# A change to a kernel

A Trainium2 kernel in raw Bass for eight cores. Each change is traced through the code before it is run; then its result is given, and at the end why.

## The inputs

From the reference program:

~~~python
kernel_name = 'mk_conv_preact_d2_conv_nhwc192_0cebe4'
~~~

The reference program's inputs, by name, type and shape, before any split over the cores:

~~~text
x: float32 [64, 56, 56, 192]
L0_conv_qkv_w: float32 [192, 576]
L0_conv_qkv_b: float32 [576]
L0_conv_proj_w: float32 [192, 192]
L0_conv_proj_b: float32 [192]
L0_conv_rel_table: float32 [169, 6]
L1_conv_w: float32 [3, 3, 1, 192]
L1_conv_b: float32 [192]
~~~

## The kernel

This version passes the check below. Parts that the changes do not touch are left out, as marked.

~~~python
import concourse.bass as bass
from concourse import mybir
from contextlib import ExitStack
CORES = 8
BATCH, HH, WW, CH = 64, 56, 56, 192
IMAGES = BATCH // CORES
WS, SHIFT, HEADS = 7, 3, 6
HD = CH // HEADS
STRIPS = HH // WS
WIN = WW // WS
L = WS * WS
TOK = WIN * L
PIX = HH * WW
ALL = IMAGES * STRIPS
MAIN = 128
TAIL = CH - MAIN
WP = 64
WN = 50
# ... lines 19 to 25 stand in the diff
MAIN_ROWS = 59
HALF = 28
TAIL_ROWS = 31
TAPS = (4, 0, 1, 2, 3, 5, 6, 7, 8)
MAIN_DRAIN, TAIL_DRAIN = 6, 2
CONSTS = 11
MAIN_STEP, TAIL_STEP = WS, 8
STEPS = STRIPS // 2
# ... lines 34 to 36 left out
def swin_conv_kernel(nc, x, wqkv, vecs, bias, mask, gavg, convw, ident_d, y_main, y_tail):
    f32, f32r = mybir.dt.float32, mybir.dt.float32r
    ALU, ACT, AX = mybir.AluOpType, mybir.ActivationFunctionType, mybir.AxisListType
    ctx = ExitStack()
    with ctx:
        def sb(name, shape, dt=f32):
            return ctx.enter_context(nc.sbuf_tensor(name, shape, dt))
        def sem(name):
            return ctx.enter_context(nc.semaphore(name))
        XS = PIX
        Xm = sb("Xm", [128, NX * XS])
        Xt = sb("Xt", [128, NX * XS // 2])
        x1m = sb("x1m", [128, 2 * MAIN_ROWS * XW])
# ... lines 50 to 56 stand in the diff
        qt = sb("qt", [TAIL, 2, TOK])
        kt = sb("kt", [TAIL, 2, TOK])
        V = sb("V", [128, 3, PAIRS, CH])
        sT = sb("sT", [128, UNITS, TOK])
# ... lines 61 to 63 left out
        P = sb("P", [128, 2, UNITS * WIN * 64])
# ... lines 65 to 72 left out
        NW = 3 * CH
        NWP = NW + CH + TAIL
        wf = P[:, :, :].rearrange("p a b -> p (a b)")[:, 0:NWP]
        wm = sb("wm", [128, NW + CH + TAIL])
        wth = sb("wth", [128, NW + CH + TAIL], f32r)
        wtl = sb("wtl", [128, NW + CH + TAIL], f32r)
        vec = sb("vec", [128, 12])
        zeros = sb("zeros", [128, 2 * MAIN_ROWS])
        BM = sb("BM", [128, 2, UNITS, TOK])
        G = sb("G", [128, 2, 256])
        cw = sb("cw", [128, 2, 9])
# ... lines 84 to 89 stand in the diff
        wsum = sb("wsum", [128, 2])
        st1 = sb("st1", [128, 2, STRIPS, 6])
        st2 = sb("st2", [128, 2, STRIPS + 1, 6])
# ... lines 93 to 102 stand in the diff
        weff = sb("weff", [128, 2, 2, 9])
        b2 = sb("b2", [128, 2, 2])
        def bank(name, n=1):
            return ctx.enter_context(nc.psum_tensor(name, [128, n, 512], f32))
        psS, psC, psO, psR = bank("psS", 3), bank("psC"), bank("psO", 2), bank("psR", 2)
        ST0 = 400
        x_loaded = sem("x_loaded")
        consts = sem("consts")
# ... lines 111 to 114 left out
        pool_ready = sem("pool_ready")
        w_high = sem("w_high")
        w_low = sem("w_low")
        bias_parts = sem("bias_parts")
        bias_ready = sem("bias_ready")
# ... lines 120 to 128 left out
        normed = sem("normed")
        high = sem("high")
        low_t = sem("low_t")
        qk_done = sem("qk_done")
        v_done = sem("v_done")
        qk_out = sem("qk_out")
        v_out = sem("v_out")
        s_done = sem("s_done")
        group_scored = sem("group_scored")
        biased = sem("biased")
# ... lines 139 to 145 left out
        pt_out = sem("pt_out")
        av_done = sem("av_done")
        o_high = sem("o_high")
        o_low = sem("o_low")
# ... lines 150 to 158 stand in the diff
        prods = sem("prods")
# ... lines 160 to 166 stand in the diff
                return 0
            if strip > last:
                strip, part = last, per
            return strip * per + part
        def tok(v):
            return v.rearrange("p (w t) -> p w t", t=WP)[:, :, 0:L]
        def wt(v):
            return v.rearrange("p (w t) -> p w t", t=L)
        def xmain(n, r):
            return Xm[:, bass.ds((n % NX) * XS + r * TOK, TOK)]
        def xtail(n, r, p0=None, p1=None):
            p = 0 if r < STRIPS // 2 else 64
            p0, p1 = (p, p + 64) if p0 is None else (p0, p1)
            return Xt[p0:p1, bass.ds((n % NX) * (XS // 2) + r % (STRIPS // 2) * TOK, TOK)]
# ... lines 181 to 183 left out
        def x1main(n, r0, nr, c0, ncol):
            return grid(x1m, 0, 128, (n % 2) * (MAIN_ROWS * XW), MAIN_ROWS, r0, nr, c0, ncol)
        def x1tail(n, p0, p1, r0, nr, c0, ncol):
            return grid(x1t, p0, p1, (n % 2) * (TAIL_ROWS * XW), TAIL_ROWS, r0, nr, c0, ncol)
# ... lines 188 to 192 left out
        def stage(t_img, r, lag):
            k = r - lag
            return t_img + k // STRIPS, k % STRIPS
        def live(n, r):
            return 0 <= n < IMAGES
        def streamed(n, r, until):
            return live(n, r) and not (n == IMAGES - 1 and r >= until)
# ... lines 200 to 205 left out
        def step(n, r):
            return n * STEPS + r // 2
        LAST_STEP = IMAGES * STEPS - 1
        def closes(n, r):
            return r == STRIPS - 1 and live(n, r)
        def place(n, r, k):
            return (5 * gidx(n, r) + k) % 2
        def gidx(n, r):
            return n * STRIPS + r
# ... lines 215 to 221 stand in the diff
            base = drain_at + sum(d[2] for d in drain_list[:k]) * WW
            return Xm[:, base:base + drain_list[k][2] * WW]
# ... lines 224 to 233 left out
        def _(sp):
            half, quarter = PIX // 2, 4 * TOK
            sp.dma_start(Xm[:, 0:quarter], x[0, 0:128, 0:quarter]).then_inc(x_first[0], 16)
            for p0, c0 in ((0, 0), (64, half)):
                sp.dma_start(Xt[p0:p0 + 64, 0:half], x[0, 128:192, c0:c0 + half]).then_inc(x_first[1], 16)
# ... lines 239 to 245 stand in the diff
                        sp.wait_ge(x_loaded, 48 * (m - 1))
                    sp.wait_ge(resid, upto(4, gidx(m - NX, STRIPS - 1), 4))
                    load(m)
                cn, cr = stage(n, r, LAG_CONV)
                if streamed(cn, cr, MAIN_DRAIN):
                    sp.wait_ge(conv_m, 8 * (gidx(cn, cr) + 1))
# ... lines 252 to 254 left out
                if cr % 2 and streamed(cn, cr, 2 * TAIL_DRAIN):
                    q = cr // 2
                    sp.wait_ge(conv_p, 8 * (step(cn, cr) + 1))
# ... lines 258 to 276 left out
        def _(pe):
# ... lines 278 to 347 left out
            def qk(n, r, j):
# ... lines 349 to 356 left out
                mixed(psR[:, place(n, r, j), 0:WIN * WN], slice(128 * j, 128 * j + 128), even(xn[:, r % 2, :]),
                      even(xts[:, r % 2, :]), True).then_inc(qk_done, 1)
# ... lines 359 to 362 left out
            def values(n, r, i):
                g = gidx(n, r)
                pe.wait_ge(qk_out, upto(4, g, 2 * i + 2))
                for pr in range(2):
                    p = 2 * i + pr
                    last = mixed(psR[:, place(n, r, 3 + i), pr * CH:pr * CH + CH], slice(2 * CH, 3 * CH),
                                 windows(xn[:, r % 2, :], p), windows(xts[:, r % 2, :], p), False)
                last.then_inc(v_done, 1)
            def project(n, r, tl):
                g = gidx(n, r)
                if tl == 0:
                    pe.wait_ge(o_high, upto(2, g, 2))
# ... lines 375 to 393 stand in the diff
                e1, e2 = stage(n, r, LAG_PROJ + 1), stage(n, r, LAG_PROJ + 2)
                if (n, r) == (-1, STRIPS - 1):
                    fold()
# ... lines 397 to 409 stand in the diff
                    project(*e, 0)
                    project(*e, 1)
# ... lines 412 to 416 left out
                    qk(*b, 1)
                if live(*o):
# ... lines 419 to 444 stand in the diff
            last_image = IMAGES - 1
            pe.wait_ge(fixed, FIX * IMAGES)
# ... lines 447 to 453 stand in the diff
                for i, tap in enumerate(TAPS):
                    if k == 0:
# ... lines 456 to 460 left out
                    done = mm(out[:, 0:rows * WW], diagonal(is_tail, tap), v, start=(i == 0), stop=(i == 8))
                done.then_inc(drain_conv, 1)
        @block.scalar
        def _(act):
            A = nc.scalar.activation
            act.dma_start(G[:, :, :], gavg).then_inc(groups_loaded, 16)
            for dst, src in ((vec[:, :], vecs), (wm[:, :], wqkv[0:128, :]),
                             (wf[0:64, :], wqkv[128:192, :]), (wf[64:128, :], wqkv[128:192, :]),
                             (b0[0:64, :, :], bias[0:64, 0:UNITS, :]), (b0[64:128, :, :], bias[64:128, UNITS:HEADS, :]),
                             (mk[:, :, 0, :], mask[:, :, 0, :]), (mk[0:64, :, 1, :], mask[64:128, :, 1, :]),
# ... lines 471 to 498 stand in the diff
                g = gidx(n, r)
                act.wait_ge(qk_done, upto(3, g, j + 1))
                if j == 0:
                    act.wait_ge(s_done, upto(3, g - 2, 3))
                if j == 0:
                    A(wt(qm[:, r % 2, :]), win50(psR[:, place(n, r, j), 0:WIN * WN]), ACT.Identity, scale=SCALE,
                      bias=bq[:, 0:1]).then_inc(qk_out, 1)
                elif j == 1:
                    A(wt(km[:, r % 2, :]), win50(psR[:, place(n, r, j), 0:WIN * WN]), ACT.Identity, bias=vk[:, 0:1]).then_inc(qk_out, 1)
                else:
                    A(wt(qt[:, r % 2, :]), win50(psR[0:64, place(n, r, j), 0:WIN * WN]), ACT.Identity, scale=SCALE,
                      bias=bq[0:64, 1:2]).then_inc(qk_out, 1)
                    A(wt(kt[:, r % 2, :]), win50(psR[64:128, place(n, r, j), 0:WIN * WN]), ACT.Identity,
                      bias=vec[64:128, 3:4]).then_inc(qk_out, 1)
# ... lines 513 to 519 left out
            def exponentials(n, r, u):
                g = gidx(n, r)
                act.wait_ge(centred, upto(3, g, u + 1))
                dst = P[:, r % 2, u * WIN * 64:(u + 1) * WIN * 64].rearrange("p (w j) -> p w j", j=64)[:, :, 0:L]
                A(dst, sT[:, u, :].rearrange("p (w j) -> p w j", j=L), ACT.Exp).then_inc(exped, 1)
# ... lines 525 to 547 left out
            def products(n, r, share):
                q, g = r // 2, step(n, r)
                def shifted(tap):
                    return x1tail(n, 0, 128, TAIL_STEP * q + tap // 3, tail_rows(q), tap % 3, WW)
                if share == 0 and q == 0:
                    act.wait_ge(fixed, FIX * (n + 1))
                if share == 0:
                    if g >= 2:
                        act.wait_ge(stored_t[q % 2], 16 * (g // 2))
                    A(yt[:, q % 2, 0:tail_rows(q) * WW].rearrange("p (a b) -> p a b", b=WW), shifted(TAPS[0]),
                      ACT.Identity, scale=weff[:, n % 2, 1, TAPS[0]:TAPS[0] + 1], bias=b2[:, n % 2, 1:2]).then_inc(prods, 1)
                for i in (2 * share, 2 * share + 1):
                    if 8 * g + i >= RING:
                        act.wait_ge(conv_p, 8 * g + i - RING + 1)
                    tap = TAPS[1 + i]
                    A(product(q, i).rearrange("p (a b) -> p a b", b=WW), shifted(tap),
# ... lines 564 to 606 stand in the diff
                    evacuate_o(*o, 0)
# ... lines 608 to 615 stand in the diff
            for k, (is_tail, _, rows, out) in enumerate(drain_list):
                act.wait_ge(drain_conv, k + 1)
                A(drain_y(k), out[:, 0:rows * WW], ACT.Identity,
                  bias=b2[:, (IMAGES - 1) % 2, int(is_tail):int(is_tail) + 1]).then_inc(drain_out, 1)
        @block.gpsimd
        def _(pool):
            TT = nc.gpsimd.tensor_tensor
            for buf in (xn[:, :, :], xts[:, :, :].bitcast(f32)):
                spare = buf.rearrange("p b (w t) -> p (b w) t", t=WP)[:, :, L:WP]
                nc.gpsimd.memset(spare, 0.0)
# ... lines 626 to 631 stand in the diff
                for row in range(2):
                    for u in range(UNITS):
                        TT(BM[:, row, u, 0:TOK - L].rearrange("p (w j) -> p w j", j=L),
                           b0[:, u, :].unsqueeze(1).to_broadcast([128, WIN - 1, L]),
                           mk[:, row, 0, :].unsqueeze(1).to_broadcast([128, WIN - 1, L]), ALU.add)
                    last = TT(BM[:, row, :, TOK - L:TOK], b0[:, :, :],
                              mk[:, row, 1, :].unsqueeze(1).to_broadcast([128, UNITS, L]), ALU.add)
                last.then_inc(bias_table, 1)
                pool.wait_ge(w_low, 1)
                pool.wait_ge(folded, 1)
                for b in range(2):
                    last = nc.gpsimd.memset(P[:, b, :].rearrange("p (s j) -> p s j", j=64)[:, :, L:64], 0.0)
                last.then_inc(p_clear, 1)
            def per_window(v):
                return v.unsqueeze(2).to_broadcast([128, WIN, L])
            def centre(n, r, u):
# ... lines 648 to 650 left out
                TT(v, v, per_window(mx[:, u, :]), ALU.subtract).then_inc(centred, 1)
            def normalise(n, r, u):
                g = gidx(n, r)
                pool.wait_ge(recip, upto(3, g, u + 1))
                v = P[:, r % 2, u * WIN * 64:(u + 1) * WIN * 64].rearrange("p (w j) -> p w j", j=64)[:, :, 0:L]
                TT(v, v, per_window(rc[:, u, :]), ALU.mult).then_inc(probs, 1)
            def low_tail(n, r):
                g = gidx(n, r)
# ... lines 659 to 665 stand in the diff
                acc = yt[:, q % 2, 0:tail_rows(q) * WW]
                for i in (2 * share, 2 * share + 1):
                    pool.wait_ge(prods, 9 * g + i + 2)
# ... lines 669 to 707 stand in the diff
        @block.vector
        def _(dve):
            v_ = nc.vector
            v_.memset(zeros[:, :], 0.0)
            v_.memset(psS[:, :, 0:WIN * L], 0.0).then_inc(psum_clear, 1)
            dve.wait_ge(psum_clear, 1)
            def setup():
                dve.wait_ge(pool_ready, 1)
# ... lines 716 to 722 stand in the diff
                dve.wait_ge(bias_parts, 1)
                v_.tensor_tensor(bpc[:, :], bp[:, :], vcv, ALU.add).then_inc(bias_ready, 1)
            def x_statistics(n, r):
                g = gidx(n, r)
                if n == 0 and r in (0, STRIPS // 2):
                    dve.wait_ge(x_first[r // 2], 16)
                    if r == 0:
                        dve.wait_ge(x_first[1], 32)
                if r == 0:
# ... lines 732 to 738 stand in the diff
                v_.bn_stats(st1[:, 0, r, :], xmain(n, r)).then_inc(x_stats, 1 if r < STRIPS // 2 else 2)
            def add_bias(n, r, u):
                g = gidx(n, r)
# ... lines 742 to 744 left out
                v_.tensor_tensor(sT[:, u, :], psS[:, u, 0:TOK], BM[:, int(r == STRIPS - 1), u, :],
                                 ALU.add).then_inc(biased, 1)
            def maxima(n, r, u):
                g = gidx(n, r)
                dve.wait_ge(biased, upto(3, g, u + 1))
                v_.reduce_max(mx[:, u, :], sT[:, u, :].rearrange("p (w j) -> p w j", j=L), AX.X).then_inc(maxed, 1)
            def sums(n, r, u):
# ... lines 752 to 754 left out
                v_.reduce_sum(sm[:, u, :], src, AX.X).then_inc(summed, 1)
# ... lines 756 to 760 left out
            def o_lows(n, r):
                g = gidx(n, r)
                dve.wait_ge(o_high, upto(2, g, 2))
                v_.tensor_tensor(by_pair(ots[64:128, :]), attended(1), by_pair(ots[0:64, :].bitcast(f32)),
                                 ALU.subtract).then_inc(o_low, 1)
            def residual(n, r, tl):
                g = gidx(n, r)
# ... lines 768 to 774 stand in the diff
                    return v.rearrange("p (w a b) -> p w a b", a=WS, b=WS)[:, :, a0:a1, :]
                def rows(v):
                    return v.rearrange("p a (w b) -> p w a b", b=WS)
                def part(tile_, a0, a1):
                    if tile_ == 0:
                        dst = x1main(n, 1 + r0 + a0 + (a0 >= cut), a1 - a0, 4, WW)
                        src, xin = psO[:, 0, 0:TOK], xmain(n, r)
                    else:
                        up = r < STRIPS // 2
                        row = 1 + r0 + a0 + (a0 >= cut) - (0 if up else HALF)
                        dst = x1tail(n, 0 if up else 64, 64 if up else 128, row, a1 - a0, 4, WW)
                        src, xin = psO[0:64, 1, 0:TOK], xtail(n, r)
                    return v_.tensor_tensor(rows(dst), win(src, a0, a1), win(xin, a0, a1), ALU.add)
                if cut < WS:
                    part(tl, 0, cut).then_inc(resid, 1)
                    part(tl, cut, WS).then_inc(resid, 1)
                else:
                    part(tl, 0, WS).then_inc(resid, 2)
# ... lines 793 to 799 stand in the diff
                row = 1 + r0 - (HALF if p0 else 0)
                rr = r % (STRIPS // 2)
                for a0, a1, more in [(0, 4, 0), (4, WS, 1)] if pad else [(0, WS, 0)]:
                    i1 = v_.bn_stats(st2[:, 0, r + more, :], x1main(n, 1 + r0 + a0 + more, a1 - a0, 4, WW))
                for a0, a1, more in [(0, 4, 0), (4, WS, 1)] if rr == 3 else [(0, WS, 0)]:
                    i2 = v_.bn_stats(st2[p0:p0 + 64, 1, rr + more, :],
                                     x1tail(n, p0, p0 + 64, row + a0 + (more if pad else 0), a1 - a0, 4, WW))
# ... lines 807 to 879 stand in the diff
                tap = TAPS[i]
                v = x1main(n, MAIN_STEP * r + tap // 3, main_rows(r), tap % 3, WW)
                out = acc
                if i == 1:
                    dve.wait_ge(conv_start, g + 1)
                else:
                    dve.wait_ge(conv_m, 8 * g + i - 1)
                if i == 8:
                    out = ym[:, r % 2, 0:main_rows(r) * WW].rearrange("p (a b) -> p a b", b=WW)
                    if g >= 2:
                        dve.wait_ge(stored[r % 2], 16 * (g // 2))
                v_.scalar_tensor_tensor(out=out, in0=v, scalar=weff[:, n % 2, 0, tap:tap + 1], in1=acc,
# ... lines 892 to 899 stand in the diff
                    setup_projection()
                conv = streamed(*c, MAIN_DRAIN)
# ... lines 902 to 912 left out
                if live(*s):
                    add_bias(*s, 2)
# ... lines 915 to 924 stand in the diff
                    sums(*s, 0)
                if conv:
                    convolve(*c, 3)
# ... lines 928 to 938 left out
                if conv:
# ... lines 940 to 970 stand in the diff
            schedule(slot)
_SHAPES = [(IMAGES, 128, MAIN_ROWS * WW - 2 * WW), (IMAGES, 128, (TAIL_ROWS - 2) * WW)]
# ... lines 973 to 993 left out
    cw = _np.asarray(L1_conv_w).reshape(9, CH)
# ... lines 995 to 999 left out
    bias = _np.zeros((128, HEADS, L), f)
# ... lines 1001 to 1031 left out
    tail = _np.concatenate([yt[:, 1, :, 26:], yt[:, 0, :, :28], yt[:, 1, :, :25]], axis=2)
    y = _np.concatenate([main, tail], axis=1).transpose(0, 2, 3, 1)
    return _np.ascontiguousarray(y)
~~~

## The check

Each version is built for the chip and then run in the instruction-level simulator with its race detector on. The run must end, and the outputs must be finite and agree with the reference within bounds. A version can fail by a data race, a semaphore race, a deadlock, NaN or inf, wrong values, a read of memory that it has not written, or a refusal by the build. The simulator fills memory that was never written with NaN and refuses most reads of bytes that still belong to an earlier tile.

## Change 1, to the kernel above

~~~diff
--- before.py
+++ after.py
@@ -19,7 +19,7 @@
 NX = 3
 GROUP = CH // 32
 EPS = 1e-5
-LAG_STATS, LAG_NORM, LAG_SCORES, LAG_OUT, LAG_PROJ, LAG_CONV, LAG_TAIL = -10, -1, 1, 2, 3, 12, 13
+LAG_STATS, LAG_NORM, LAG_SCORES, LAG_OUT, LAG_PROJ, LAG_CONV, LAG_TAIL = -11, -1, 1, 2, 3, 14, 14
 UNITS = HEADS // 2
 PAIRS = WIN // 2
 XW = 60
@@ -50,7 +50,7 @@
         x1t = sb("x1t", [128, 2 * TAIL_ROWS * XW])
         XN = WIN * WP
         xn = sb("xn", [128, 2, XN])
-        nt = sb("nt", [TAIL, TOK])
+        nt = sb("nt", [TAIL, 2, TOK])
         xts = sb("xts", [128, 2, XN], f32r)
         qm = sb("qm", [128, 2, TOK])
         km = sb("km", [128, 2, TOK])
@@ -84,6 +84,8 @@
         tick = sb("tick", [128, 3])
         ident = sb("ident", [128, 128])
         half = sb("half", [128, 2])
+        ones = sb("ones", [128, 2])
+        eps = sb("eps", [128, 2])
         bp = sb("bp", [128, 2])
         bq = sb("bq", [128, 2])
         bpc = sb("bpc", [128, 2])
@@ -93,10 +95,10 @@
         mv = sb("mv", [128, 2, 2, 2])
         dv = sb("dv", [128, 2, 2])
         t2 = sb("t2", [128, 2, 2])
-        gme = sb("gme", [128, 2, 2])
+        avg = sb("avg", [128, 2, 2, 2])
         gve = sb("gve", [128, 2, 2])
-        rs = sb("rs", [128, 2, 2])
-        nb1 = sb("nb1", [128, 2])
+        rs = sb("rs", [128, 2, 2, 2])
+        nb1 = sb("nb1", [128, 2, 2])
         mfill = sb("mfill", [128, 2])
         ms = sb("ms", [128, 2])
         mw = sb("mw", [128, 2])
@@ -150,9 +152,10 @@
         proj_done = sem("proj_done")
         resid = sem("resid")
         x1_stats = sem("x1_stats")
+        gathered = [sem("gathered1"), sem("gathered2")]
+        averaged = [sem("averaged1"), sem("averaged2")]
+        taken = [sem("taken1"), sem("taken2")]
         gn = [sem("gn1"), sem("gn2")]
-        gn_pe = [sem("gn1_pe"), sem("gn2_pe")]
-        gn_pow = [sem("gn1_pow"), sem("gn2_pow")]
         fixed = sem("fixed")
         conv_m = sem("conv_m")
         conv_start = sem("conv_start")
@@ -160,7 +163,7 @@
         conv_p = sem("conv_p")
         stored = [sem("stored0"), sem("stored1")]
         stored_t = [sem("stored_t0"), sem("stored_t1")]
-        GN_DVE = [9, 15]
+        GN, GATHER = [6, 11], [3, 4]
         FIX = 12
         def upto(per, strip, part, last=ALL - 1):
             if strip < 0:
@@ -215,7 +218,7 @@
         def parts(first, end, banks):
             return [(r, min(8, end - r), bank) for r, bank in zip(range(first, end, 8), banks)]
         drain_main = parts(MAIN_DRAIN * MAIN_STEP, MAIN_ROWS - 2, [psS[:, 1, :], psS[:, 2, :], psR[:, 1, :]])
-        drain_tail = parts(TAIL_DRAIN * TAIL_STEP, TAIL_ROWS - 2, [psR[:, 0, :], psC[:, 0, :]])
+        drain_tail = parts(TAIL_DRAIN * TAIL_STEP, TAIL_ROWS - 2, [psR[:, 0, :], psO[:, 0, :]])
         drain_list = [(False, *d) for d in drain_main] + [(True, *d) for d in drain_tail]
         diag_at, drain_at = (IMAGES - 3) % NX * XS, (IMAGES - 2) % NX * XS
         def drain_y(k):
@@ -239,7 +242,7 @@
             sp.dma_start(Xm[:, quarter:PIX], x[0, 0:128, quarter:PIX]).then_inc(x_first[2], 16)
             def slot(n, r):
                 m = n + 2
-                if r == 3 and 1 <= m < IMAGES:
+                if r == 2 and 1 <= m < IMAGES:
                     if m == 1:
                         sp.wait_ge(consts, 16 * CONSTS)
                     else:
@@ -375,19 +378,20 @@
                     pe.wait_ge(o_low, upto(1, g, 1))
                 c0 = NW + 128 * tl
                 mixed(psO[:, tl, 0:TOK], slice(c0, c0 + 128), om[:, :], ots[:, :], True).then_inc(proj_done, 1)
-            def averages(k, n, i, s, o):
+            def averages(k, n, i, b):
                 src = t2[:, k, :] if i else mv[:, k, :, 0]
-                pe.wait_ge(gn[k], upto(GN_DVE[k], n, (3 + k, 7 + k)[i], IMAGES - 1))
-                if live(*s):
-                    pe.wait_ge(biased, upto(3, gidx(*s), 3))
-                if i and live(*o):
-                    pe.wait_ge(pt_out, upto(3, gidx(*o), 3))
+                if i:
+                    pe.wait_ge(gn[k], upto(GN[k], n, 3, IMAGES - 1))
+                else:
+                    pe.wait_ge(gathered[k], upto(GATHER[k], n, GATHER[k], IMAGES - 1))
+                pe.wait_ge(v_out, upto(2, gidx(*b) - 1, 2))
+                pe.wait_ge(qk_out, upto(4, gidx(*b), 1))
                 for tl in range(2):
                     c0 = ST0 + 8 * k + 4 * i + tl
-                    p = psS[:, 2, c0:c0 + 1]
+                    p = psR[:, place(*b, 2), c0:c0 + 1]
                     mm(p, G[:, 0, 128 * tl:128 * tl + 128], src[:, 0:1], start=True, stop=False)
                     last = mm(p, G[:, 1, 128 * tl:128 * tl + 128], src[:, 1:2], start=False, stop=True)
-                last.then_inc(gn_pe[k], 1)
+                last.then_inc(averaged[k], 1)
             def slot(n, r):
                 s, o, e, b = stage(n, r, LAG_SCORES), stage(n, r, LAG_OUT), stage(n, r, LAG_PROJ), (n, r)
                 a1, a2 = stage(n, r, LAG_STATS + 1), stage(n, r, LAG_STATS + 2)
@@ -397,13 +401,9 @@
                 if (n, r) == (0, 0):
                     pe.wait_ge(w_low, 1)
                     pe.wait_ge(pool_ready, 1)
-                    pe.wait_ge(bias_ready, 2)
+                    pe.wait_ge(bias_ready, 3)
                 if (n, r) == (0, LAG_OUT):
                     pe.wait_ge(p_clear, 1)
-                if closes(*a2):
-                    pe.wait_ge(gn[0], upto(GN_DVE[0], a2[0], 8, IMAGES - 1))
-                if closes(*e2):
-                    pe.wait_ge(gn[1], upto(GN_DVE[1], e2[0], 9, IMAGES - 1))
                 if live(*s):
                     scores(*s)
                 if live(*e):
@@ -419,26 +419,22 @@
                     attend(*o, 0)
                     transpose_probs(*o, 1)
                 if closes(*e1):
-                    averages(1, e1[0], 0, s, o)
+                    averages(1, e1[0], 0, b)
+                if closes(*e2):
+                    averages(1, e2[0], 1, b)
                 if closes(*a1):
-                    averages(0, a1[0], 0, s, o)
+                    averages(0, a1[0], 0, b)
+                if closes(*a2):
+                    averages(0, a2[0], 1, b)
                 if live(*b):
                     qk(*b, 2)
                 if live(*o):
                     attend(*o, 1)
-                    if closes(*e1):
-                        pe.wait_ge(gn[1], upto(GN_DVE[1], e1[0], 6, IMAGES - 1))
-                    if closes(*a1):
-                        pe.wait_ge(gn[0], upto(GN_DVE[0], a1[0], 5, IMAGES - 1))
                     transpose_probs(*o, 2)
                 if live(*b):
                     values(*b, 0)
                 if live(*o):
                     attend(*o, 2)
-                if closes(*e1):
-                    averages(1, e1[0], 1, s, o)
-                if closes(*a1):
-                    averages(0, a1[0], 1, s, o)
                 if live(*b):
                     values(*b, 1)
             schedule(slot)
@@ -447,7 +443,7 @@
             pe.wait_ge(v_out, 2 * ALL)
             pe.wait_ge(pt_out, 3 * ALL)
             pe.wait_ge(resid, 4 * ALL)
-            pe.wait_ge(conv_m, 8 * ((IMAGES - 1) * STRIPS + MAIN_DRAIN))
+            pe.wait_ge(taken[1], 2 * IMAGES)
             for k, (is_tail, row, rows, out) in enumerate(drain_list):
                 if k == len(drain_main):
                     pe.wait_ge(diag_tail, 9)
@@ -471,28 +467,36 @@
                              (mk[64:128, :, 1, :], mask[64:128, :, 1, :]), (cw[:, :, :], convw),
                              (ident[:, :], ident_d)):
                 act.dma_start(dst, src).then_inc(consts, 16)
-            act.wait_ge(consts, 16 * CONSTS)
-            A(wth[:, :], wf, ACT.Copy).then_inc(w_high, 1)
+            def split_weights():
+                act.wait_ge(consts, 16 * CONSTS)
+                A(wth[:, :], wf, ACT.Copy).then_inc(w_high, 1)
+            def take_averages(k, n, i, b):
+                if live(*b):
+                    act.wait_ge(qk_done, upto(3, gidx(*b), 3))
+                act.wait_ge(averaged[k], upto(2, n, i + 1, IMAGES - 1))
+                act.wait_ge(gn[k], upto(GN[k], n - 1, GN[k], IMAGES - 1))
+                c0 = ST0 + 8 * k + 4 * i
+                A(avg[:, k, i, :], psR[:, place(*b, 2), c0:c0 + 2], ACT.Copy, scale=1.0 if i else -1.0).then_inc(taken[k], 1)
             def normalise(n, r, tl):
                 g = gidx(n, r)
                 if r == 0 and tl == 0:
-                    act.wait_ge(gn[0], upto(GN_DVE[0], n, GN_DVE[0], IMAGES - 1))
+                    act.wait_ge(gn[0], upto(GN[0], n, GN[0], IMAGES - 1))
                     if n:
                         act.wait_ge(x_loaded, 48 * n)
                 if tl == 0:
                     act.wait_ge(v_done, upto(2, g - 2, 2))
-                    A(tok(xn[:, r % 2, :]), wt(xmain(n, r)), ACT.Identity, scale=rs[:, 0, 0:1],
-                      bias=nb1[:, 0:1]).then_inc(normed, 1)
+                    A(tok(xn[:, r % 2, :]), wt(xmain(n, r)), ACT.Identity, scale=rs[:, 0, n % 2, 0:1],
+                      bias=nb1[:, n % 2, 0:1]).then_inc(normed, 1)
                     return
-                act.wait_ge(low_t, upto(1, g - 1, 1))
+                act.wait_ge(low_t, upto(1, g - 2, 1))
                 p0 = 0 if r < STRIPS // 2 else 64
-                A(wt(nt[:, :]), wt(xtail(n, r)), ACT.Identity, scale=rs[p0:p0 + 64, 0, 1:2],
-                  bias=nb1[p0:p0 + 64, 1:2]).then_inc(normed, 1)
+                A(wt(nt[:, r % 2, :]), wt(xtail(n, r)), ACT.Identity, scale=rs[p0:p0 + 64, 0, n % 2, 1:2],
+                  bias=nb1[p0:p0 + 64, n % 2, 1:2]).then_inc(normed, 1)
             def split(n, r):
                 g = gidx(n, r)
                 act.wait_ge(normed, upto(2, g, 2))
                 act.wait_ge(v_done, upto(2, g - 2, 2))
-                A(tok(xts[0:64, r % 2, :]), wt(nt[:, :]), ACT.Copy).then_inc(high, 1)
+                A(tok(xts[0:64, r % 2, :]), wt(nt[:, r % 2, :]), ACT.Copy).then_inc(high, 1)
             def win50(v):
                 return v.rearrange("p (w t) -> p w t", t=WN)[:, :, 0:L]
             def evacuate_qk(n, r, j):
@@ -564,43 +568,52 @@
                       ACT.Copy, scale=weff[:, n % 2, 1, tap:tap + 1]).then_inc(prods, 1)
             def slot(n, r):
                 s, o, b, c = stage(n, r, LAG_SCORES), stage(n, r, LAG_OUT), (n, r), stage(n, r, LAG_TAIL)
-                m = stage(n, r, LAG_NORM)
+                m, cm = stage(n, r, LAG_NORM), stage(n, r, LAG_CONV)
+                a1, a2 = stage(n, r, LAG_STATS + 1), stage(n, r, LAG_STATS + 2)
+                e1, e2 = stage(n, r, LAG_PROJ + 1), stage(n, r, LAG_PROJ + 2)
+                if (n, r) == (-1, STRIPS - 2):
+                    split_weights()
                 if (n, r) == (0, 0):
-                    act.wait_ge(bias_ready, 2)
+                    act.wait_ge(bias_ready, 3)
                     act.wait_ge(pool_ready, 1)
                 if c == (IMAGES - 1, 0):
                     main_diagonals()
-                cm = stage(n, r, LAG_CONV)
-                if live(*m):
-                    normalise(*m, 0)
+                tail = streamed(*c, 2 * TAIL_DRAIN)
                 if streamed(*cm, MAIN_DRAIN):
                     first_tap(*cm)
                 if live(*m):
+                    normalise(*m, 0)
                     normalise(*m, 1)
-                if streamed(*c, 2 * TAIL_DRAIN):
-                    products(*c, c[1] % 2 * 2 + 0)
                 if live(*s):
                     exponentials(*s, 0)
+                if live(*m):
+                    split(*m)
                 if live(*b):
                     evacuate_qk(*b, 0)
-                if live(*s):
-                    exponentials(*s, 1)
                 if live(*o):
                     evacuate_pt(*o, 0)
+                if live(*s):
+                    exponentials(*s, 1)
                 if live(*b):
                     evacuate_qk(*b, 1)
-                if live(*s):
-                    exponentials(*s, 2)
                 if live(*o):
                     evacuate_pt(*o, 1)
+                if live(*s):
+                    exponentials(*s, 2)
+                if closes(*e1):
+                    take_averages(1, e1[0], 0, b)
+                if closes(*e2):
+                    take_averages(1, e2[0], 1, b)
+                if closes(*a1):
+                    take_averages(0, a1[0], 0, b)
+                if closes(*a2):
+                    take_averages(0, a2[0], 1, b)
                 if live(*b):
                     evacuate_qk(*b, 2)
                 if live(*o):
                     evacuate_pt(*o, 2)
-                if live(*m):
-                    split(*m)
-                if streamed(*c, 2 * TAIL_DRAIN):
-                    products(*c, c[1] % 2 * 2 + 1)
+                if tail:
+                    products(*c, c[1] % 2 * 2 + 0)
                 if live(*b):
                     evacuate_v(*b, 0)
                 if live(*o):
@@ -608,8 +621,10 @@
                     evacuate_o(*o, 1)
                 if live(*b):
                     evacuate_v(*b, 1)
+                if tail:
+                    products(*c, c[1] % 2 * 2 + 1)
             def main_diagonals():
-                act.wait_ge(gn[1], GN_DVE[1] * IMAGES)
+                act.wait_ge(gn[1], GN[1] * IMAGES)
                 for i, tap in enumerate(TAPS):
                     A(diagonal(False, tap), ident[:, :], ACT.Copy, scale=weff[:, (IMAGES - 1) % 2, 0, tap:tap + 1]).then_inc(diag_main, 1)
             schedule(slot)
@@ -626,6 +641,8 @@
             for b in range(2):
                 nc.gpsimd.memset(x1main(b, 54, 1, 0, XW), 0.0)
                 nc.gpsimd.memset(x1tail(b, 0, 128, 26, 5, 0, XW), 0.0)
+            nc.gpsimd.memset(ones[:, :], 1.0)
+            nc.gpsimd.memset(eps[:, :], EPS)
             nc.gpsimd.memset(half[:, :], -0.5).then_inc(pool_ready, 1)
             def tables():
                 pool.wait_ge(consts, 16 * CONSTS)
@@ -659,7 +676,7 @@
                 if g == 1:
                     pool.wait_ge(p_clear, 1)
                 pool.wait_ge(high, upto(1, g, 1))
-                TT(tok(xts[64:128, r % 2, :]), wt(nt[:, :]), tok(xts[0:64, r % 2, :].bitcast(f32)), ALU.subtract).then_inc(low_t, 1)
+                TT(tok(xts[64:128, r % 2, :]), wt(nt[:, r % 2, :]), tok(xts[0:64, r % 2, :].bitcast(f32)), ALU.subtract).then_inc(low_t, 1)
                 pool.wait_ge(low_t, upto(1, g, 1))
             def add_products(n, r, share):
                 q, g = r // 2, step(n, r)
@@ -669,39 +686,107 @@
                     if i:
                         pool.wait_ge(conv_p, 8 * g + i)
                     TT(acc, acc, product(q, i), ALU.add).then_inc(conv_p, 1)
-            def power(k, n):
-                pool.wait_ge(gn[k], upto(GN_DVE[k], n, 8 + k, IMAGES - 1))
-                if n == 0 and k == 0:
-                    pool.wait_ge(pool_ready, 1)
+            def after(k, n, done):
+                pool.wait_ge(gn[k], upto(GN[k], n, done, IMAGES - 1))
+            def second_moments(k, n):
+                pool.wait_ge(taken[k], upto(2, n, 1, IMAGES - 1))
+                TT(dv[:, k, :], mv[:, k, :, 0], avg[:, k, 0, :], ALU.add).then_inc(gn[k], 1)
+                after(k, n, 1)
+                TT(t2[:, k, :], dv[:, k, :], dv[:, k, :], ALU.mult).then_inc(gn[k], 1)
+                after(k, n, 2)
+                TT(t2[:, k, :], t2[:, k, :], mv[:, k, :, 1], ALU.add).then_inc(gn[k], 1)
+            def inverse_deviations(k, n):
+                pool.wait_ge(pool_ready, 1)
+                pool.wait_ge(taken[k], upto(2, n, 2, IMAGES - 1))
                 if k == 0:
-                    pool.wait_ge(normed, upto(2, gidx(n - 1, STRIPS - 1), 2))
-                TT(rs[:, k, :], gve[:, k, :], half[:, :], ALU.pow).then_inc(gn_pow[k], 1)
-                pool.wait_ge(gn_pow[k], upto(1, n, 1, IMAGES - 1))
+                    pool.wait_ge(normed, upto(2, gidx(n - 2, STRIPS - 1), 2))
+                TT(gve[:, k, :], avg[:, k, 1, :], eps[:, :], ALU.add).then_inc(gn[k], 1)
+                after(k, n, 4)
+                TT(rs[:, k, n % 2, :], gve[:, k, :], half[:, :], ALU.pow).then_inc(gn[k], 1)
+                after(k, n, 5)
+            def input_norm(n):
+                inverse_deviations(0, n)
+                TT(nb1[:, n % 2, :], avg[:, 0, 0, :], rs[:, 0, n % 2, :], ALU.mult).then_inc(gn[0], 1)
+                after(0, n, 6)
+            def conv_weights(n):
+                p = n % 2
+                pool.wait_ge(bias_ready, 3)
+                pool.wait_ge(conv_m, upto(8, gidx(n - 2, STRIPS - 1), 8))
+                pool.wait_ge(prods, upto(9, step(n - 2, STRIPS - 1), 9, LAST_STEP))
+                inverse_deviations(1, n)
+                TT(mfill[:, :], avg[:, 1, 0, :], bp[:, :], ALU.add).then_inc(gn[1], 1)
+                TT(weff[:, p, :, :], cw[:, :, :], rs[:, 1, p, :].unsqueeze(2).to_broadcast([128, 2, 9]), ALU.mult).then_inc(gn[1], 1)
+                after(1, n, 6)
+                TT(ms[:, :], mfill[:, :], rs[:, 1, p, :], ALU.mult).then_inc(gn[1], 1)
+                after(1, n, 7)
+                TT(weff[:, p, :, 4], weff[:, p, :, 4], ones[:, :], ALU.add).then_inc(gn[1], 1)
+                after(1, n, 8)
+                TT(mw[:, :], ms[:, :], wsum[:, :], ALU.mult).then_inc(gn[1], 1)
+                after(1, n, 10)
+                TT(b2[:, p, :], bpc[:, :], mw[:, :], ALU.add).then_inc(gn[1], 1)
+            def pads(n):
+                copy = nc.gpsimd.tensor_copy
+                after(1, n, 11)
+                pool.wait_ge(resid, upto(4, gidx(n, STRIPS - 1), 4))
+                def fill(dst, rows, cols, tl, p0=0):
+                    z = zeros[p0:128, 0:rows * cols].rearrange("p (r c) -> p r c", c=cols)
+                    v = mfill[p0:128, tl:tl + 1].unsqueeze(2).to_broadcast([128 - p0, rows, cols])
+                    TT(dst, z, v, ALU.subtract).then_inc(fixed, 1)
+                def fixes(done):
+                    pool.wait_ge(fixed, upto(FIX, n, done, IMAGES - 1))
+                R, C = MAIN_ROWS, TAIL_ROWS
+                copy(x1main(n, 1, R - 2, 1, 3), x1main(n, 1, R - 2, 57, 3)).then_inc(fixed, 1)
+                copy(x1tail(n, 0, 128, 1, C - 2, 1, 3), x1tail(n, 0, 128, 1, C - 2, 57, 3)).then_inc(fixed, 1)
+                fixes(1)
+                fill(x1main(n, 0, R, 0, XW)[:, :, 0:58:57], R, 2, 0)
+                fixes(2)
+                fill(x1tail(n, 0, 128, 0, C, 0, XW)[:, :, 0:58:57], C, 2, 1)
+                fixes(3)
+                fill(x1main(n, 54, 1, 0, XW), 1, XW, 0)
+                fixes(5)
+                fill(x1tail(n, 64, 128, 26, 1, 0, XW), 1, XW, 1, 64)
+                fixes(6)
+                copy(x1main(n, 0, 1, 0, XW), x1main(n, R - 2, 1, 0, XW)).then_inc(fixed, 1)
+                copy(x1main(n, R - 1, 1, 0, XW), x1main(n, 1, 1, 0, XW)).then_inc(fixed, 1)
+                fixes(8)
+                copy(x1tail(n, 0, 64, 0, 1, 0, XW), x1tail(n, 64, 128, 29, 1, 0, XW)).then_inc(fixed, 1)
+                fixes(9)
+                copy(x1tail(n, 0, 64, 29, 1, 0, XW), x1tail(n, 64, 128, 1, 1, 0, XW)).then_inc(fixed, 1)
+                fixes(10)
+                copy(x1tail(n, 64, 128, 0, 1, 0, XW), x1tail(n, 0, 64, 28, 1, 0, XW)).then_inc(fixed, 1)
+                fixes(11)
+                copy(x1tail(n, 64, 128, 30, 1, 0, XW), x1tail(n, 0, 64, 1, 1, 0, XW)).then_inc(fixed, 1)
+                fixes(12)
             def slot(n, r):
                 s, m, c = stage(n, r, LAG_SCORES), stage(n, r, LAG_NORM), stage(n, r, LAG_TAIL)
-                a1, e1 = stage(n, r, LAG_STATS + 1), stage(n, r, LAG_PROJ + 1)
+                a1, a2 = stage(n, r, LAG_STATS + 1), stage(n, r, LAG_STATS + 2)
+                e1, e2 = stage(n, r, LAG_PROJ + 1), stage(n, r, LAG_PROJ + 2)
+                tail = streamed(*c, 2 * TAIL_DRAIN)
                 if live(*s):
                     centre(*s, 0)
                     centre(*s, 1)
-                if streamed(*c, 2 * TAIL_DRAIN):
+                if tail:
                     add_products(*c, c[1] % 2 * 2 + 0)
                 if live(*s):
                     centre(*s, 2)
                     normalise(*s, 0)
-                if streamed(*c, 2 * TAIL_DRAIN):
-                    add_products(*c, c[1] % 2 * 2 + 1)
-                if live(*s):
                     normalise(*s, 1)
-                if closes(*e1):
-                    power(1, e1[0])
-                if closes(*a1):
-                    power(0, a1[0])
-                if live(*s):
                     normalise(*s, 2)
                 if live(*m):
                     if live(*s):
                         pool.wait_ge(probs, upto(3, gidx(*s), 3))
                     low_tail(*m)
+                if closes(*e1):
+                    second_moments(1, e1[0])
+                if closes(*a1):
+                    second_moments(0, a1[0])
+                if closes(*a2):
+                    input_norm(a2[0])
+                if closes(*e2):
+                    conv_weights(e2[0])
+                    pads(e2[0])
+                if tail:
+                    add_products(*c, c[1] % 2 * 2 + 1)
                 if (n, r) == (-1, STRIPS - 1):
                     tables()
             schedule(slot)
@@ -716,7 +801,7 @@
                 dve.wait_ge(w_high, 1)
                 v_.tensor_tensor(wtl[:, :], wf, wth[:, :].bitcast(f32), ALU.subtract).then_inc(w_low, 1)
                 v_.tensor_scalar(bq[:, :], vq, SCALE, None, ALU.mult).then_inc(bias_ready, 1)
-                v_.reduce_sum(wsum[:, :], cw[:, :, :], AX.X)
+                v_.reduce_sum(wsum[:, :], cw[:, :, :], AX.X).then_inc(bias_ready, 1)
             def setup_projection():
                 dve.wait_ge(folded, 1)
                 v_.tensor_tensor(bp[:, :], psC[:, 0, ST0:ST0 + 2], vpj, ALU.add).then_inc(bias_parts, 1)
@@ -732,7 +817,7 @@
                     dve.wait_ge(ticked, upto(1, n - 1, 1, IMAGES - 1))
                     if n:
                         dve.wait_ge(x_loaded, 48 * n)
-                    dve.wait_ge(gn[0], upto(GN_DVE[0], n - 1, 3, IMAGES - 1))
+                    dve.wait_ge(gathered[0], upto(3, n - 1, 3, IMAGES - 1))
                     v_.tensor_copy(tick[:, 2:3], zeros[:, 0:1]).then_inc(ticked, 1)
                 if r < STRIPS // 2:
                     v_.bn_stats(st1[:, 1, r, :], xtail(n, r, 0, 128)).then_inc(x_stats, 1)
@@ -768,7 +853,7 @@
                 dve.wait_ge(proj_done, upto(2, g, tl + 1))
                 if tl == 0:
                     dve.wait_ge(conv_m, upto(8, gidx(n - 2, min(STRIPS - 1, r + 1)), 8))
-                    dve.wait_ge(prods, upto(9, (n - 2) * STEPS + min(3, 2 + r // 2), 9, LAST_STEP))
+                    dve.wait_ge(prods, upto(9, (n - 2) * STEPS + (1, 1, 2, 3, 3, 3, 3, 3)[r], 9, LAST_STEP))
                 r0 = WS * r
                 cut = 53 - r0 if r == STRIPS - 1 else WS
                 def win(v, a0, a1):
@@ -793,7 +878,7 @@
             def x1_statistics(n, r):
                 dve.wait_ge(resid, upto(4, gidx(n, r), 4))
                 if r == 0:
-                    dve.wait_ge(gn[1], upto(GN_DVE[1], n - 1, 3, IMAGES - 1))
+                    dve.wait_ge(gathered[1], upto(4, n - 1, 3, IMAGES - 1))
                 r0 = WS * r
                 pad = r == STRIPS - 1
                 p0 = 0 if r < STRIPS // 2 else 64
@@ -807,73 +892,17 @@
                 i1.then_inc(x1_stats, 1)
                 i2.then_inc(x1_stats, 1)
             def norm_gather(k, n):
-                dve.wait_ge(gn[k], upto(GN_DVE[k], n - 1, GN_DVE[k], IMAGES - 1))
+                dve.wait_ge(gn[k], upto(GN[k], n - 1, 3, IMAGES - 1))
                 dve.wait_ge((x_stats, x1_stats)[k], upto(2, gidx(n, STRIPS - 1), 2))
-                v_.tensor_copy(tick[:, k:k + 1], zeros[:, 0:1]).then_inc(gn[k], 1)
+                v_.tensor_copy(tick[:, k:k + 1], zeros[:, 0:1]).then_inc(gathered[k], 1)
                 if k == 0:
-                    v_.bn_aggr(mv[:, 0, 0, :], st1[:, 0, :, :]).then_inc(gn[k], 1)
-                    v_.bn_aggr(mv[:, 0, 1, :], st1[:, 1, 0:STRIPS // 2, :]).then_inc(gn[k], 1)
+                    v_.bn_aggr(mv[:, 0, 0, :], st1[:, 0, :, :]).then_inc(gathered[k], 1)
+                    v_.bn_aggr(mv[:, 0, 1, :], st1[:, 1, 0:STRIPS // 2, :]).then_inc(gathered[k], 1)
                 else:
-                    v_.bn_aggr(mv[:, 1, 0, :], st2[:, 0, 0:9, :]).then_inc(gn[k], 1)
-                    v_.bn_aggr(mv[:, 1, 1, :], st2[:, 1, 0:5, :]).then_inc(gn[k], 1)
-                    dve.wait_ge(gn[k], upto(GN_DVE[k], n, 3, IMAGES - 1))
-                    v_.tensor_tensor(mv[:, 1, :, 0], mv[:, 1, :, 0], bp[:, :], ALU.add).then_inc(gn[k], 1)
-            def norm_mean(k, n):
-                c0 = ST0 + 8 * k
-                dve.wait_ge(gn_pe[k], upto(2, n, 1, IMAGES - 1))
-                v_.tensor_tensor(dv[:, k, :], mv[:, k, :, 0], psS[:, 2, c0:c0 + 2], ALU.subtract).then_inc(gn[k], 1)
-                v_.tensor_copy(gme[:, k, :], psS[:, 2, c0:c0 + 2]).then_inc(gn[k], 1)
-                dve.wait_ge(gn[k], upto(GN_DVE[k], n, 4 + k, IMAGES - 1))
-                v_.tensor_tensor(t2[:, k, :], dv[:, k, :], dv[:, k, :], ALU.mult).then_inc(gn[k], 1)
-                dve.wait_ge(gn[k], upto(GN_DVE[k], n, 6 + k, IMAGES - 1))
-                v_.tensor_tensor(t2[:, k, :], t2[:, k, :], mv[:, k, :, 1], ALU.add).then_inc(gn[k], 1)
-            def norm_var(k, n):
-                c0 = ST0 + 8 * k
-                dve.wait_ge(gn_pe[k], upto(2, n, 2, IMAGES - 1))
-                v_.tensor_scalar(gve[:, k, :], psS[:, 2, c0 + 4:c0 + 6], EPS, None, ALU.add).then_inc(gn[k], 1)
-            def norm_finish(k, n):
-                dve.wait_ge(gn_pow[k], upto(1, n, 1, IMAGES - 1))
-                if k == 0:
-                    dve.wait_ge(normed, upto(2, gidx(n - 1, STRIPS - 1), 2))
-                    v_.scalar_tensor_tensor(out=nb1[:, :], in0=gme[:, 0, :], scalar=-1.0,
-                                                 in1=rs[:, 0, :], op0=ALU.mult, op1=ALU.mult).then_inc(gn[k], 1)
-                else:
-                    dve.wait_ge(conv_m, upto(8, gidx(n - 2, STRIPS - 1), 8))
-                    dve.wait_ge(prods, upto(9, step(n - 2, STRIPS - 1), 9, LAST_STEP))
-                    v_.tensor_tensor(mfill[:, :], gme[:, 1, :], bp[:, :], ALU.subtract).then_inc(gn[k], 1)
-                    v_.tensor_tensor(weff[:, n % 2, :, :], cw[:, :, :],
-                                          rs[:, 1, :].unsqueeze(2).to_broadcast([128, 2, 9]), ALU.mult).then_inc(gn[k], 1)
-                    dve.wait_ge(gn[k], upto(GN_DVE[k], n, 10, IMAGES - 1))
-                    v_.tensor_tensor(ms[:, :], mfill[:, :], rs[:, 1, :], ALU.mult).then_inc(gn[k], 1)
-                    dve.wait_ge(gn[k], upto(GN_DVE[k], n, 11, IMAGES - 1))
-                    v_.tensor_scalar(weff[:, n % 2, :, 4], weff[:, n % 2, :, 4], 1.0, None, ALU.add).then_inc(gn[k], 1)
-                    dve.wait_ge(gn[k], upto(GN_DVE[k], n, 12, IMAGES - 1))
-                    v_.tensor_tensor(mw[:, :], ms[:, :], wsum[:, :], ALU.mult).then_inc(gn[k], 1)
-            def pads(n):
-                def fill(dst, rows, cols, tl, p0=0):
-                    z = zeros[p0:128, 0:rows * cols].rearrange("p (r c) -> p r c", c=cols)
-                    v_.tensor_scalar(dst, z, mfill[p0:128, tl:tl + 1], None, ALU.add).then_inc(fixed, 1)
-                R, C = MAIN_ROWS, TAIL_ROWS
-                v_.tensor_copy(x1main(n, 1, R - 2, 1, 3), x1main(n, 1, R - 2, 57, 3)).then_inc(fixed, 1)
-                v_.tensor_copy(x1tail(n, 0, 128, 1, C - 2, 1, 3), x1tail(n, 0, 128, 1, C - 2, 57, 3)).then_inc(fixed, 1)
-                dve.wait_ge(gn[1], upto(GN_DVE[1], n, 14, IMAGES - 1))
-                v_.tensor_tensor(b2[:, n % 2, :], bpc[:, :], mw[:, :], ALU.subtract).then_inc(gn[1], 1)
-                dve.wait_ge(fixed, upto(FIX, n, 1, IMAGES - 1))
-                fill(x1main(n, 0, R, 0, XW)[:, :, 0:58:57], R, 2, 0)
-                dve.wait_ge(fixed, upto(FIX, n, 2, IMAGES - 1))
-                fill(x1tail(n, 0, 128, 0, C, 0, XW)[:, :, 0:58:57], C, 2, 1)
-                dve.wait_ge(fixed, upto(FIX, n, 3, IMAGES - 1))
-                fill(x1main(n, 54, 1, 0, XW), 1, XW, 0)
-                dve.wait_ge(fixed, upto(FIX, n, 4, IMAGES - 1))
-                fill(x1tail(n, 64, 128, 26, 1, 0, XW), 1, XW, 1, 64)
-                dve.wait_ge(fixed, upto(FIX, n, 5, IMAGES - 1))
-                v_.tensor_copy(x1main(n, 0, 1, 0, XW), x1main(n, R - 2, 1, 0, XW)).then_inc(fixed, 1)
-                v_.tensor_copy(x1main(n, R - 1, 1, 0, XW), x1main(n, 1, 1, 0, XW)).then_inc(fixed, 1)
-                dve.wait_ge(fixed, upto(FIX, n, 6, IMAGES - 1))
-                v_.tensor_copy(x1tail(n, 0, 64, 0, 1, 0, XW), x1tail(n, 64, 128, 29, 1, 0, XW)).then_inc(fixed, 1)
-                v_.tensor_copy(x1tail(n, 0, 64, 29, 1, 0, XW), x1tail(n, 64, 128, 1, 1, 0, XW)).then_inc(fixed, 1)
-                v_.tensor_copy(x1tail(n, 64, 128, 0, 1, 0, XW), x1tail(n, 0, 64, 28, 1, 0, XW)).then_inc(fixed, 1)
-                v_.tensor_copy(x1tail(n, 64, 128, 30, 1, 0, XW), x1tail(n, 0, 64, 1, 1, 0, XW)).then_inc(fixed, 1)
+                    v_.bn_aggr(mv[:, 1, 0, :], st2[:, 0, 0:9, :]).then_inc(gathered[k], 1)
+                    v_.bn_aggr(mv[:, 1, 1, :], st2[:, 1, 0:5, :]).then_inc(gathered[k], 1)
+                    dve.wait_ge(gathered[k], upto(4, n, 3, IMAGES - 1))
+                    v_.tensor_tensor(mv[:, 1, :, 0], mv[:, 1, :, 0], bp[:, :], ALU.add).then_inc(gathered[k], 1)
             def convolve(n, r, i):
                 g = gidx(n, r)
                 acc = psC[:, 0, 0:main_rows(r) * WW].rearrange("p (a b) -> p a b", b=WW)
@@ -892,8 +921,7 @@
                                         op0=ALU.mult, op1=ALU.add).then_inc(conv_m, 1)
             def slot(n, r):
                 s, o, e = stage(n, r, LAG_SCORES), stage(n, r, LAG_OUT), stage(n, r, LAG_PROJ)
-                a, a1, e1 = stage(n, r, LAG_STATS), stage(n, r, LAG_STATS + 1), stage(n, r, LAG_PROJ + 1)
-                c = stage(n, r, LAG_CONV)
+                a, c = stage(n, r, LAG_STATS), stage(n, r, LAG_CONV)
                 if (n, r) == (-1, STRIPS - 2):
                     setup()
                 if (n, r) == (-1, STRIPS - 1):
@@ -915,10 +943,6 @@
                     maxima(*s, 2)
                 if conv:
                     convolve(*c, 2)
-                if closes(*e1):
-                    norm_mean(1, e1[0])
-                if closes(*a1):
-                    norm_mean(0, a1[0])
                 if c == (IMAGES - 1, 0):
                     tail_diagonals()
                 if live(*s):
@@ -940,31 +964,24 @@
                     convolve(*c, 5)
                 if live(*s):
                     reciprocals(*s, 2)
-                if closes(*e1):
-                    norm_var(1, e1[0])
-                if closes(*a1):
-                    norm_var(0, a1[0])
-                if conv:
-                    convolve(*c, 6)
-                if live(*a):
-                    x_statistics(*a)
-                if closes(*a):
-                    norm_gather(0, a[0])
                 if closes(*e):
                     norm_gather(1, e[0])
                 if conv:
+                    convolve(*c, 6)
+                if live(*a) and a[0] != 1:
+                    x_statistics(*a)
+                if n == 0 and 1 <= r <= STRIPS // 2:
+                    x_statistics(1, 2 * r - 2)
+                    x_statistics(1, 2 * r - 1)
+                if closes(*a):
+                    norm_gather(0, a[0])
+                if conv:
                     convolve(*c, 7)
-                if closes(*e1):
-                    norm_finish(1, e1[0])
-                    pads(e1[0])
-                if closes(*a1):
-                    norm_finish(0, a1[0])
-                if conv:
                     convolve(*c, 8)
                 if live(*o):
                     o_lows(*o)
             def tail_diagonals():
-                dve.wait_ge(gn[1], GN_DVE[1] * IMAGES)
+                dve.wait_ge(gn[1], GN[1] * IMAGES)
                 for tap in range(9):
                     v_.tensor_scalar(diagonal(True, tap), ident[:, :], weff[:, (IMAGES - 1) % 2, 1, tap:tap + 1], None,
                                      ALU.mult).then_inc(diag_tail, 1)
~~~

### Trace

1. Hunks in order.
- Lags: LAG_STATS -11, LAG_CONV 14, LAG_TAIL 14.
- `nt` gets two halves. `ones`, `eps` and `avg` are new, and `rs` and `nb1` are doubled by image.
- Semaphores `gathered`, `averaged` and `taken` replace `gn_pe` and `gn_pow`. GN=[6,11], GATHER=[3,4].
- The second tail drain moves from psC to psO[:,0]. SP loads at r==2.
- PE: `averages` writes psR columns 400 and up instead of psS bank 2, with new waits. The `bias_ready` count is 3. The drain waits for `taken[1]`.
- ACT: `split_weights` is deferred, `take_averages` is new, `nt` halves are used, and the slot order is rearranged (`products` moved).
- Pool: gets the norm arithmetic, `conv_weights` and `pads`. The slot is rearranged.
- DVE: loses that arithmetic, `wsum` increments `bias_ready`, `residual` waits on other steps, and image 1's statistics move to slots 1 to 4.

2. Lags. Do the statistics arrive before their use? Image 0 closes at global slot 7-11=-4, a1 at -3, a2 at -2. The first `normalise` (lag -1) is at slot -1 and waits `gn[0]` >= 6. DVE gathers at -4, PE averages at -3 and -2, and Pool runs `input_norm` at -2. The order is consistent. At -2 ACT runs `split_weights` first, which waits only on constant DMAs, and DVE `setup` waits w_high from it. No cycle there. The wait that covers G on PE is in left-out lines.

3. Counts of gn. k=0: dv, t2, t2, gve, rs, nb1 = 6. k=1: three, gve 4, rs 5, mfill 6, weff 7, ms 8, tap 4 at 9, mw 10, b2 11. `after(1, n, 6)` precedes ms, 7 precedes the tap-4 add, 8 precedes mw, 10 precedes b2. Each read is behind its writer's count.

4. Signs. `scale=-1.0` for i=0 makes avg = -mean. So dv = mv - mean and nb1 = -mean*rs. mfill = bp - mean is the negative of the old one, `fill` subtracts it from zero, and b2 adds a negative mw. The values equal the old ones.

5. Who writes `ones` and `eps` before their read? The Pool memsets stand before the one that increments pool_ready, and `inverse_deviations` waits for it. `wsum`: bias_ready is bq 1, wsum 2, bpc 3, and `conv_weights` waits 3.

6. psR bank. place(g,2) = (5g+2)%2 = g%2. The previous users of that bank are values(g-1,0), at 5g-2, and qk(g,0). The waits `v_out` upto(2,g-1,2) and `qk_out` upto(4,g,1) cover both. Columns 400 to 413 lie beyond WIN*WN=400. The `qk(*b, 2)` that follows clears has_written bits of the bank but not the data, as the Trainium skill's PSUM page states, so the averages stay readable. ACT reads after `qk_done` >= 3g+3. The next PE write there, values(g,1), waits qk_out 4, which ACT issues after `take_averages`. No collision shows.

7. Pads on Pool. fixed: copies 1, 2; fills 3 to 6; row copies 7, 8; tail rows 9 to 12. The fill of columns 0 and 57 waits 1, the tail fill waits 2, row 54 waits 3, tail row 26 waits 5, and the cross-partition copies wait 8, 9, 10, 11. The skill's GPSIMD page warns that consecutive Pool instructions do not order the cores. Here copy 9 reads partitions 64-127 behind a wait of 8, so the hazard is closed. zeros holds 118 columns, and the largest use is 59*2=118.

8. `residual` wait on prods. r=0 writes tail rows 1-7, and step 0 reads 0-9, so step 1 is enough. r=1 writes 8-14: steps 0 and 1. r=2 writes 15-21, up to step 2 (16-25). r=3 writes 22-28, up to step 3. The table (1,1,2,3,...) matches. Timing: step 3 ends in slot 8n+5, residual r=3 is in 8n+6.

9. DVE image 1 statistics. Slots 1 to 4 give strips 0 to 7, and closes(a) for image 1 is at slot 15-11=4, after `x_statistics(1, 7)`. Its loads are issued at SP slot (-1,2). Consistent.

10. The rearranged ACT slot against the Pool slot. ACT now runs: first_tap, normalise, `exponentials(*s, 0)`, split, evacuate 0, `exponentials(*s, 1)`, evacuate 1, `exponentials(*s, 2)`, take_averages, evacuate_qk 2, evacuate_pt 2, then `products(*c, c[1] % 2 * 2 + 0)`. Before the change that products call stood ahead of all three exponentials.
Pool still runs: `centre(*s, 0)`, `centre(*s, 1)`, `add_products(*c, c[1] % 2 * 2 + 0)`, `centre(*s, 2)`. Does Pool wait inside add_products for something ACT issues only after centre 2?

11. First trip, slots before 14: `tail` is false since c = (negative, ·) is not live. Pool passes from centre 1 to centre 2 and ACT proceeds.
Slot 14, (n,r)=(1,6): c=(0,0) with lag 14 in both engines, `streamed` is true, s=(1,5) with gidx 13, and s is live.
Pool: centre 0 and centre 1 bring centred to 3*13+2=41. add_products share 0, g=0, i=0: `pool.wait_ge(prods, 9 * g + i + 2)` asks prods >= 2.
prods is incremented only in ACT's `products`. Its first call gives 1 (yt) and then 2 (i=0), and that call is the one in slot 14. So prods is 0.
ACT: `exponentials(1, 5, 2)` runs `act.wait_ge(centred, upto(3, g, u + 1))`, which is centred >= 42. The 42nd increment is centre(1,5,2), which stands in Pool behind the blocked add.

12. Could another path break the ring? The centred increment is the last line of `centre`. Its left-out lines only precede it, and no printed line on another engine increments centred or prods. ACT's wait sits on its own in-order stream, so the later `products` cannot overtake it. ACT waits for Pool and Pool waits for ACT, whatever the timings. The closed loop involves no unseen RING value, since the first products at g=0, i=0 never get issued.

13. Remaining places. The drain in psO[:,0] waits `resid` 4*ALL, and psO's projection readers are then finished. Share 1 at the end of both slots matches. `nt[:, r % 2, :]` is guarded by low_t of g-2.

14. Weighing. The arithmetic, counts and banks examined hold through slot 13. In slot 14 the moved first share of products forms a cycle with `add_products` ahead of `centre(*s, 2)`, certain on every schedule. No earlier race or refusal was found, though the SBUF total cannot be formed from the printed lines. The forecast is a hang with ACT at centred >= 42 and Pool at prods >= 2.

Verdict before the run: it deadlocks (chance of passing: 3 in 100).

### Result

The version deadlocked.

~~~text
DeadlockException: Deadlock detected!
simulate(): machine quiescent with 44 timeline(s) still parked — deadlock:
  core 0 I-11321: parked on SemWait { wait: SyncWait { sync_type: semaphore, id: 133, ant_name: Some("centred"), wait_mode: sem_ge_imm, wait_value: Some(42), wait_reg: None }, receive_overhead_ns: 8 }
  core 0 I-14298: parked on SemWait { wait: SyncWait { sync_type: semaphore, id: 157, ant_name: Some("prods"), wait_mode: sem_ge_imm, wait_value: Some(2), wait_reg: None }, receive_overhead_ns: 35 }
  core 0 I-16835: parked on SemWait { wait: SyncWait { sync_type: semaphore, id: 134, ant_name: Some("exped"), wait_mode: sem_ge_imm, wait_value: Some(42), wait_reg: None }, receive_overhead_ns: 7 }
  core 0 I-2501: parked on SemWait { wait: SyncWait { sync_type: semaphore, id: 139, ant_name: Some("pt_out"), wait_mode: sem_ge_imm, wait_value: Some(39), wait_reg: None }, receive_overhead_ns: 29 }
[cut]
~~~

## Trying a fix

Steps 10 to 12 of the trace found this fault in slot 14. ACT parked at centred >= 42 is `exponentials(*s, 2)`, and Pool at prods >= 2 is `add_products` share 0. DVE at exped 42 and PE at pt_out 39 are queued behind them. The rest of the message is cut.

~~~diff
--- before.py
+++ after.py
@@ -766,11 +766,10 @@
                     centre(*s, 0)
                     centre(*s, 1)
-                if tail:
-                    add_products(*c, c[1] % 2 * 2 + 0)
-                if live(*s):
                     centre(*s, 2)
                     normalise(*s, 0)
                     normalise(*s, 1)
                     normalise(*s, 2)
+                if tail:
+                    add_products(*c, c[1] % 2 * 2 + 0)
                 if live(*m):
                     if live(*s):
~~~

Pool now issues all three `centre` and `normalise` calls before it waits on prods. They need only maxima, exponentials and reciprocals, none of which waits for this slot's products, so ACT reaches share 0. Share 1 keeps its later place in both engines, and no semaphore count or allocation changes. The risk is a wait in a left-out line, or a race in the new norm or pad code that the hang hid; the printed waits there look complete. Chance of passing: 77 in 100.

The patched version failed with a data race.

~~~text
RaceCondition: Serialization hazard (Pool instruction with Q7 core 4 writing SBUF partitions 64-79 then Pool instruction with Q7 core 0 writing SBUF partitions 64-79): the earlier instruction is Pool instruction #163 and engine Pool is only synchronized with Pool instructions through #162 when the current instruction issues; two Q7 cores both reading, or both writing, the same 16 SBUF partitions at the same time can corrupt data and hang the Pool engine (seen on trn2 hardware). Make the Pool engine wait for the earlier instruction's completion before it issues the current one.
Earlier instruction:
I-14309 :  PL TensorTensor wait:S[conv_p]>=1 out=[dt.float32@yt_set:[[896, 128], [1, 448]]] in=[dt.float32@yt_set:[[896, 128], [1, 448]], dt.float32@prod_set+448:[[1792, 128], [1, 448]]] op=AluOpType.add  update:S[conv_p]++1
Current instruction:
[cut]
~~~

### A second try, on top of the first

The deadlock is gone, but the first patch fell short by its new place: it put the adds after the normalises. I-14309, Pool instruction #163, waits for conv_p >= 1 and adds into yt on 128 partitions: `add_products` with g = 0, i = 1. Core 4 serves partitions 64-79 there. Next in that slot comes `low_tail`, whose output `xts[64:128, ...]` starts at partition 64, so core 0 serves 64-79. The current instruction is cut, but this fits. Its wait for probs reaches only the last normalise, now in front of the add, and nothing waits for conv_p 2. The base kernel kept adds ahead of `normalise(*s, 2)`, so the probs wait covered them. Share 0 belongs between `centre(*s, 2)` and `normalise(*s, 0)`. Share 1 has the next slot's probs wait before the next `low_tail`; `pads` waits `fixes(5)` before its partition-64 fill.

~~~diff
--- before.py
+++ after.py
@@ -767,9 +767,10 @@
                     centre(*s, 1)
                     centre(*s, 2)
+                if tail:
+                    add_products(*c, c[1] % 2 * 2 + 0)
+                if live(*s):
                     normalise(*s, 0)
                     normalise(*s, 1)
                     normalise(*s, 2)
-                if tail:
-                    add_products(*c, c[1] % 2 * 2 + 0)
                 if live(*m):
                     if live(*s):
~~~

Both adds of share 0 now stand before the last normalise, whose probs count `low_tail` awaits, so the Pool engine is synchronized past them. The first deadlock stays closed because `centre(*s, 2)` still precedes the prods wait. Normalises now wait for ACT's share 0, but the printed consumers of their result belong to the next slot, and the base kernel held two of them behind share 1 likewise. An unseen wait or a later race in the norm code remains possible. Chance of passing: 80 in 100.

The patched version passed the check.

The run confirms that the order ends and races nowhere; the patched version was not run on a chip. It cures both faults. The second try's "nothing waits for conv_p 2" is false as written: share 1 waits for it later in the same slot, behind `low_tail`, and only Pool's path to `low_tail` lacked the wait. The race message is cut before its current instruction, so that this was `low_tail` is read from the code and fits the run that passed. That PE and DVE are queued behind rests partly on left-out lines. `normalise(*s, 0)` now waits behind share 0; a `conv_p` wait before `low_tail` is another place, untested.

## Why change 1 failed

Each engine works through its waits in program order, so two engines hang when each waits for an increment that the other issues only behind its own wait. That comes from the code and the Trainium skill's PSUM page, which calls the ScalarE and GpSimd queues strict FIFO. In the original kernel ACT issued the first `products` share ahead of the exponentials, which kept the ring open. A chip would hang too (not run).

The first patch brought a second fault. A Pool instruction's cores are counted from its operand's start partition, so two instructions with different starts can put two cores on the same 16 partitions. Where both read or both write there, the later one needs a wait or an explicit drain that covers the earlier one's completion, and program order alone does not give it. The hazard is real on trn2. The `probs` wait before `low_tail` covers an add only when the add stands ahead of the last `normalise`, as in the original kernel and in the patched version.

The trace in hindsight. The forecast was right and reached by the true cause. Step 11 decided it, and step 12 rightly ruled out another incrementer among the printed lines.

Step 12 leaned on the left-out head of `centre`. Step 8 used the left-out `tail_rows`, and step 2 left the wait for G open. The banks of step 6, the counts of steps 3 and 7 and the statistics of step 9 stand unchanged in the patched version, which passed. The race of the first try was not in the traced version, whose share-0 adds stood ahead of the normalises. Step 7 applied the rule on Pool cores to the pads, and the first patch did not apply it to `low_tail`.

To carry over. When calls are moved within one engine's slot, list for each pair of engines the waits and increments in their new program order, and check the first slot where both blocks are live: here ACT's `products` against Pool's `add_products`, and Pool's `centre` against ACT's `exponentials`. On Pool, check also which wait covers a moved call before the next instruction whose operand starts at another partition and so puts another core on the same partitions, here `low_tail`.
